# A change to a kernel

A Trainium2 kernel in Tile. Each change is traced through the code before it is run; then its result is given, and at the end why.

## The inputs

From the reference program:

~~~python
kernel_name = 'mk_perceiver_d1_seqx_r2_02f293'
~~~

The reference program's inputs, by name, type and shape:

~~~text
x: float32 [16, 64, 512]
ctx_768: float32 [16, 512, 384]
L0_xattn_Wq: float32 [512, 512]
L0_xattn_Wk: float32 [384, 512]
L0_xattn_Wv: float32 [384, 512]
L0_xattn_Wo: float32 [512, 512]
L0_xattn_bo: float32 [512]
L0_attn_Wq: float32 [512, 512]
L0_attn_Wk: float32 [512, 512]
L0_attn_Wv: float32 [512, 512]
L0_attn_Wf: float32 [16, 512]
L0_attn_Wg1: float32 [32, 512]
L0_attn_Wg2: float32 [512, 32]
L0_attn_ln_w: float32 [512]
L0_attn_Wo: float32 [512, 512]
L0_ffn_gate_w: float32 [512, 8]
L0_ffn_w1: float32 [8, 512, 2048]
L0_ffn_b1: float32 [8, 2048]
L0_ffn_w2: float32 [8, 2048, 512]
L0_ffn_b2: float32 [8, 512]
~~~

## The kernel

This version passes the check below.

~~~python
import math
from contextlib import ExitStack
import concourse.bass as bass
import concourse.tile as tile
from concourse import mybir
from concourse.masks import make_identity, make_upper_triangular
from concourse._compat import with_exitstack
F32 = mybir.dt.float32
F32R = mybir.dt.float32r
I32 = mybir.dt.int32
U32 = mybir.dt.uint32
BF16 = mybir.dt.bfloat16
AF = mybir.ActivationFunctionType
ALU = mybir.AluOpType
AX = mybir.AxisListType
PSUM = bass.MemoryType.PSUM
DRAM = bass.MemoryType.DRAM
P = 128
NB, NQ, D = 16, 64, 512
NL, DC = 512, 384
NH, HD = 8, 64
T = NB * NQ
NT = T // P
KD = D // P
KC = DC // P
KL = NL // P
EPS = 1e-5
NE, NF = 8, 2048
CAPS = [336, 304, 288, 272, 264, 256, 256, 256]
NOVER = -(-(T - min(CAPS)) // P)
SE = T + P
RING = 12
RAW = 6
S4 = 23
S3 = 8
S2 = 11
NPAD = 2
LEAD = 1
FAR = float(1 << 20)
def f32(ap):
    return ap.bitcast(F32)
@with_exitstack
def block(
    ctx: ExitStack,
    tc: tile.TileContext,
    x, ctxT, ctxN, wq, wk, wv, wo, bo,
    gq, gk, gv, wgf, wg2, lnw, go,
    gate, w1, w2, b12,
    out,
):
    nc = tc.nc
    const = ctx.enter_context(tc.tile_pool(name="const", bufs=1))
    dram = ctx.enter_context(tc.tile_pool(name="dram", bufs=1, space=DRAM))
    small = ctx.enter_context(tc.tile_pool(name="small", bufs=3))
    ident = const.tile([P, P], F32, tag="ident", name="ident")
    make_identity(nc, ident)
    mhalf = const.tile([P, 1], F32, tag="mhalf", name="mhalf")
    nc.gpsimd.memset(mhalf, -0.5)
    def lo_of(lo, src, hi, eng=None):
        (eng or nc.vector).tensor_tensor(lo, src, f32(hi), ALU.subtract)
    def mm3(ps, sh, sl, mh, ml, first, last):
        nc.tensor.matmul(ps, sh, mh, start=first, stop=False)
        nc.tensor.matmul(ps, sh, ml, start=False, stop=False)
        nc.tensor.matmul(ps, sl, mh, start=False, stop=last)
    def layernorm(dst, src, eps, key):
        st = small.tile([P, 6], F32, tag="ln_st", name=f"ln_st_{key}")
        nc.vector.bn_stats(st, src)
        mv = small.tile([P, 2], F32, tag="ln_mv", name=f"ln_mv_{key}")
        nc.vector.bn_aggr(mv, st)
        rs = small.tile([P, 1], F32, tag="ln_rs", name=f"ln_rs_{key}")
        nc.gpsimd.tensor_scalar(rs, mv[:, 1:2], eps, None, ALU.add)
        nc.gpsimd.tensor_tensor(rs, rs, mhalf, ALU.pow)
        nc.vector.tensor_scalar(dst, src, mv[:, 0:1], rs, ALU.subtract, ALU.mult)
    iotap = const.tile([P, 2], F32, tag="iotap", name="iotap")
    nc.gpsimd.iota(iotap, pattern=[[0, 2]], base=0, channel_multiplier=1, allow_small_or_imprecise_dtypes=True)
    iota8 = const.tile([P, NE], F32, tag="iota8", name="iota8")
    nc.gpsimd.iota(iota8, pattern=[[1, NE]], base=0, channel_multiplier=0, allow_small_or_imprecise_dtypes=True)
    estart = const.tile([P, NE], F32, tag="estart", name="estart")
    nc.gpsimd.tensor_scalar(estart, iota8, float(SE), None, ALU.mult)
    tri = const.tile([P, P], BF16, tag="tri", name="tri")
    make_upper_triangular(nc, tri, val=1.0, diag=False)
    ones = const.tile([P, P], BF16, tag="ones", name="ones")
    nc.gpsimd.memset(ones, 1.0)
    run = const.tile([P, NE], BF16, tag="run", name="run")
    nc.gpsimd.memset(run, 0.0)
    euler = const.tile([P, 1], F32, tag="euler", name="euler")
    nc.gpsimd.memset(euler, math.e)
    cap = const.tile([P, 64], F32, tag="cap", name="cap")
    nc.gpsimd.memset(cap, 0.0)
    for b in range(2):
        nc.gpsimd.affine_select(
            out=cap[64 * b:64 * b + 64, :], in_=cap[64 * b:64 * b + 64, :], compare_op=ALU.is_ge,
            fill=-1e30, base=0, pattern=[[1, 64]], channel_multiplier=-1)
    reset = const.tile([16, 2, 64], F32, tag="reset", name="reset")
    nc.gpsimd.memset(reset, 1.0)
    nc.gpsimd.memset(reset[:, :, 0:1], 0.0)
    lw = const.tile([P, KD], F32, tag="lw", name="lw")
    nc.sync.dma_start(lw, lnw)
    a_d = [dram.tile([4, P, KC, 512], F32, tag=f"a_d{g}", name=f"a_d{g}") for g in range(4)]
    xs_d = [dram.tile([P, 2, D], F32, tag=f"xs_d{t}", name=f"xs_d{t}") for t in range(NT)]
    x1_d = [dram.tile([P, D], F32, tag=f"x1_d{t}", name=f"x1_d{t}") for t in range(NT)]
    dc_d = [dram.tile([P, 16, 64], F32, tag=f"dc_d{t}", name=f"dc_d{t}") for t in range(NT)]
    g_d = [dram.tile([96, P], F32, tag=f"g_d{t}", name=f"g_d{t}") for t in range(NT)]
    f_d = [dram.tile([2, 16, 64], F32, tag=f"f_d{t}", name=f"f_d{t}") for t in range(NT)]
    xn_d = dram.tile([T, D], F32, tag="xn_d", name="xn_d")
    tab_d = dram.tile([NE * SE, 4], F32, tag="tab_d", name="tab_d")
    main = ctx.enter_context(ExitStack())
    ring = main.enter_context(tc.tile_pool(name="ring", bufs=RING))
    rawp = main.enter_context(tc.tile_pool(name="rawp", bufs=RAW))
    pool3 = main.enter_context(tc.tile_pool(name="pool3", bufs=S3))
    pool4 = main.enter_context(tc.tile_pool(name="pool4", bufs=S4))
    pool2 = main.enter_context(tc.tile_pool(name="pool2", bufs=S2))
    psum = main.enter_context(tc.tile_pool(name="psum", bufs=2, space=PSUM))
    def s4(shape, dt, name):
        return pool4.tile(shape, dt, tag="s4", name=name)
    def s3(shape, dt, name):
        return pool3.tile(shape, dt, tag="s3", name=name)
    def s2(shape, dt, name):
        return pool2.tile(shape, dt, tag="s2", name=name)
    def pst(shape, name):
        return psum.tile(shape, F32, tag="t", name=name, bufs=2)
    def psu(shape, name):
        return psum.tile(shape, F32, tag="u", name=name, bufs=2)
    def psw(shape, name):
        return psum.tile(shape, F32, tag="w", name=name, bufs=4)
    turn = [0]
    def split(hi, lo, raw, pool_share=0):
        nc.scalar.copy(hi, raw)
        turn[0] += 1
        on_pool = pool_share and turn[0] % pool_share == 0
        lo_of(lo, raw, hi, nc.gpsimd if on_pool else nc.vector)
    def stream(src, key, n=512, pool_share=0, scale=None, room=None):
        if room is None:
            c = ring.tile([P, 2, n], F32R, tag="ring", name=f"c_{key}")
        else:
            c = room([P, 2, n], F32R, f"c_{key}")
        r = rawp.tile([P, 512], F32, tag="raw", name=f"r_{key}")
        nc.sync.dma_start(r[:, 0:n], src)
        if scale is not None:
            nc.vector.tensor_scalar(r[:, 0:n], r[:, 0:n], scale, None, ALU.mult)
        split(c[:, 0, 0:n], c[:, 1, 0:n], r[:, 0:n], pool_share)
        return c
    gw = const.tile([P, KD, NE], F32, tag="gw", name="gw")
    GT = 256
    NG = T // GT
    def normed(g):
        xs = [s4([P, KD, GT], F32R, f"pxs_{g}_{i}") for i in range(2)]
        for u in range(GT // P):
            t = g * (GT // P) + u
            xt = s2([P, D], F32, f"pxt_{t}")
            nc.sync.dma_start(xt, x[t * P:(t + 1) * P, :])
            layernorm(xt, xt, EPS, f"a{t}")
            pt = pst([P, KD, P], f"ppt_{t}")
            for k in range(KD):
                nc.tensor.transpose(pt[:, k, :], xt[:, k * P:(k + 1) * P], ident)
            cs = slice(u * P, (u + 1) * P)
            nc.scalar.copy(xs[0][:, :, cs], pt)
            lo_of(xs[1][:, :, cs], pt, xs[0][:, :, cs])
        return xs
    def queries(g, xs):
        qd = [s4([P, 4, GT], F32R, f"qd_{g}_{i}") for i in range(2)]
        ql = [s4([64, 4, GT], F32R, f"ql_{g}_{i}") for i in range(2)]
        for j in range(4):
            pq = psu([P, GT], f"pq_{g}_{j}")
            js = slice(j * P, (j + 1) * P)
            for k in range(KD):
                mm3(pq, wqc[k][:, 0, js], wqc[k][:, 1, js], xs[0][:, k, :], xs[1][:, k, :], k == 0, k == KD - 1)
            for u in range(2):
                i, h = j // 2, 2 * (j % 2) + u
                src = pq[64 * u:64 * u + 64, :]
                nc.scalar.mul(qd[i][0:64, h, :], src, 0.125)
                nc.scalar.mul(qd[i][64:128, h, :], src, 0.125)
                nc.vector.scalar_tensor_tensor(
                    ql[i][:, h, :], src, 0.125, f32(qd[i][0:64, h, :]), ALU.mult, ALU.subtract)
        return qd, ql
    def fold(g, qd, ql, chunks=range(KC)):
        nb = GT // NQ
        for c in chunks:
            st = [s4([P, 2, NH, NQ], F32, f"ast_{g}_{c}_{i}") for i in range(2)]
            cs = slice(c * P, (c + 1) * P)
            for h in range(0, NH, 2):
                pa = psw([P, 2, nb, NQ], f"pa_{g}_{c}_{h}")
                for u in range(2):
                    pf = pa[:, u].rearrange("p b q -> p (b q)")
                    i, hh = (h + u) // 4, (h + u) % 4
                    nc.tensor.matmul(pf, stk[h + u][:, cs], qd[i][:, hh, :], start=True, stop=False)
                    nc.tensor.matmul(pf, stk[h + u][0:64, cs], ql[i][:, hh, :], start=False, stop=True)
                for i in range(2):
                    dst = st[i][:, :, h:h + 2, :].rearrange("p b h q -> p h b q")
                    src = pa[:, :, 2 * i:2 * i + 2, :]
                    if i or h == 0:
                        nc.vector.tensor_copy(dst, src)
                    else:
                        nc.scalar.copy(dst, src)
            for i in range(2):
                nc.sync.dma_start(
                    a_d[g][2 * i:2 * i + 2, :, c, :].rearrange("b p f -> p b f"),
                    st[i].rearrange("p b h q -> p b (h q)"))
    xs = [normed(0)]
    wqc = [stream(wq[:, k, :], f"wq{k}") for k in range(KD)]
    stk = []
    for h in range(NH):
        r = rawp.tile([P, 512], F32, tag="raw", name=f"rawk_{h}")
        nc.sync.dma_start(r[:, 0:DC], wk[:, h, :])
        if h % 2 == 0:
            pair = s4([P, 2, DC], F32R, f"stk_{h}")
        w = pair[:, h % 2, :]
        nc.scalar.copy(w, r[:, 0:DC])
        lo_of(w[64:128, :], r[64:128, 0:DC], w[64:128, :])
        stk.append(w)
    qq = []
    for g in range(NG):
        if g + 1 < NG:
            xs.append(normed(g + 1))
        qq.append(queries(g, xs[g]))
        if g > 0:
            fold(g - 1, *qq[g - 1])
    def load(b, part):
        if b >= NB:
            return
        if part == 0:
            ins[b] = [], [], []
        aa, tt, nn = ins[b]
        if part < KC:
            c = part
            aa.append(stream(a_d[b // 4][b % 4, :, c, :], f"a{b}_{c}"))
            tt.append(stream(ctxT[b, :, c, :], f"t{b}_{c}"))
        else:
            for l in range(KL):
                nn.append(stream(ctxN[b, :, l, :], f"n{b}_{l}", DC, 1, room=s3))
    def resident(src, n, tag):
        ws = []
        for i in range(n):
            w = s4([P, 2, 512], F32R, f"{tag}_{i}")
            r = rawp.tile([P, 512], F32, tag="raw", name=f"raw_{tag}_{i}")
            nc.sync.dma_start(r, src[:, i, :])
            split(w[:, 0, :], w[:, 1, :], r)
            ws.append(w)
        return ws
    def scores(b, hp, aa, tt):
        pss = psu([P, NL], f"s_{b}_{hp}")
        hs = slice(hp * P, (hp + 1) * P)
        for c in range(KC):
            mm3(pss, aa[c][:, 0, hs], aa[c][:, 1, hs], tt[c][:, 0, :], tt[c][:, 1, :], c == 0, c == KC - 1)
        nm = small.tile([P, 1], F32, tag="nm", name=f"nm_{b}_{hp}")
        nc.vector.tensor_reduce(nm, pss, AX.X, ALU.max, negate=True)
        p = s2([P, NL], F32, f"p_{b}_{hp}")
        sm = small.tile([P, 1], F32, tag="sm", name=f"sm_{b}_{hp}")
        nc.scalar.activation(p, pss, AF.Exp, bias=nm, accum_out=sm)
        ri = small.tile([P, 1], F32, tag="ri", name=f"ri_{b}_{hp}")
        nc.vector.reciprocal(ri, sm)
        nc.vector.tensor_scalar(p, p, ri, None, ALU.mult)
        return p
    def transp(b, hp, p, pt):
        pp = pst([P, KL, P], f"t_{b}_{hp}")
        for l in range(KL):
            nc.tensor.transpose(pp[:, l, :], p[:, l * P:(l + 1) * P], ident)
        hs = slice(hp * P, (hp + 1) * P)
        for i in range(2):
            ls = slice(2 * i, 2 * i + 2)
            nc.scalar.copy(pt[i][0][:, :, hs], pp[:, ls, :])
            lo_of(pt[i][1][:, :, hs], pp[:, ls, :], pt[i][0][:, :, hs])
    def ctx_av(b, c, nn, pt, o):
        po = psw([P, NH, NQ], f"o_{b}_{c}")
        pf = po.rearrange("p h q -> p (h q)")
        cs = slice(c * P, (c + 1) * P)
        for l in range(KL):
            mm3(pf, nn[l][:, 0, cs], nn[l][:, 1, cs], pt[l // 2][0][:, l % 2, :], pt[l // 2][1][:, l % 2, :], l == 0, l == KL - 1)
        nc.scalar.copy(o[0][:, :, b % 2, :], po)
        lo_of(o[1][:, :, b % 2, :], po, o[0][:, :, b % 2, :])
    def value_fold(t, oo):
        at = s4([P, 2, KD, P], F32R, f"at_{t}")
        for jj in range(2):
            pv = psw([P, 2, 2, P], f"v_{t}_{jj}")
            for ju in range(2):
                j = 2 * jj + ju
                js = slice(j * P, (j + 1) * P)
                o = pv[:, ju, :, :].rearrange("p a b -> p (a b)")
                for c in range(KC):
                    mh, ml = (oo[c][i][:, 2 * j:2 * j + 2, :, :].rearrange("p h b q -> p (h b q)") for i in range(2))
                    mm3(o, wvs[c][:, 0, js], wvs[c][:, 1, js], mh, ml, c == 0, c == KC - 1)
            for u in range(2):
                us = slice(64 * u, 64 * u + 64)
                js = slice(2 * jj, 2 * jj + 2)
                nc.scalar.copy(at[us, 0, js, :], pv[us, :, u, :])
                lo_of(at[us, 1, js, :], pv[us, :, u, :], at[us, 0, js, :])
        return at
    def project(t, at):
        xt = s2([P, D], F32, f"x_{t}")
        nc.sync.dma_start(xt, x[t * P:(t + 1) * P, :])
        bt = s2([P, D], F32, f"bo_{t}")
        nc.sync.dma_start(bt, bo.partition_broadcast(P))
        nc.gpsimd.tensor_tensor(xt, xt, bt, ALU.add)
        pw = psw([P, D], f"pw_{t}")
        for k in range(KD):
            mm3(pw, at[:, 0, k, :], at[:, 1, k, :], wos[k][:, 0, :], wos[k][:, 1, :], k == 0, k == KD - 1)
        nc.vector.tensor_tensor(xt, pw, xt, ALU.add)
        nc.sync.dma_start(x1_d[t], xt)
        xn = s2([P, D], F32, f"xn_{t}")
        layernorm(xn, xt, EPS, f"b{t}")
        return xn
    def spread(t, xn):
        pt = pst([P, KD, P], f"tx1_{t}")
        for k in range(KD):
            nc.tensor.transpose(pt[:, k, :], xn[:, k * P:(k + 1) * P], ident)
        xs = s4([P, 2, KD, P], F32R, f"xs_{t}")
        nc.scalar.copy(xs[:, 0], pt)
        lo_of(xs[:, 1], pt, xs[:, 0])
        nc.sync.dma_start(xs_d[t], f32(xs).rearrange("p i k q -> p i (k q)"))
        return xs
    def decays(t, xs):
        pf = psw([48, P], f"pf_{t}")
        for k in range(KD):
            mm3(pf, wgs[:, 0, k, :], wgs[:, 1, k, :], xs[:, 0, k, :], xs[:, 1, k, :], k == 0, k == KD - 1)
        g1 = small.tile([96, P], F32R, tag="g1", name=f"g1_{t}", bufs=3)
        for i in range(3):
            nc.scalar.copy(g1[32 * i:32 * i + 32, :], pf[0:32, :])
        lo_of(g1[64:96, :], pf[0:32, :], g1[64:96, :])
        nc.sync.dma_start(g_d[t], f32(g1))
        az = small.tile([16, P], F32, tag="az", name=f"az_{t}", bufs=1)
        nc.scalar.activation(az, pf[32:48, :], AF.Abs)
        nc.scalar.activation(az, az, AF.Exp, scale=-1.0)
        nc.scalar.activation(az, az, AF.Ln, bias=1.0)
        nc.vector.scalar_tensor_tensor(az, pf[32:48, :], 0.0, az, ALU.min, ALU.subtract)
        fc = small.tile([16, P], F32, tag="fc", name=f"fc_{t}", bufs=2)
        nc.vector.tensor_tensor_scan(fc, reset.rearrange("h b t -> h (b t)"), az, 0.0, ALU.mult, ALU.add)
        nc.sync.dma_start(f_d[t].rearrange("b h t -> h b t"), fc.rearrange("h (b t) -> h b t", b=2))
        fb = s4([P, 16, 64], F32, f"fb_{t}")
        for b in range(2):
            nc.sync.dma_start(fb[64 * b:64 * b + 64].rearrange("p h t -> p (h t)"),
                              f_d[t][b].rearrange("h t -> (h t)").partition_broadcast(64))
        return fc, fb
    def decay_mask(t, fc, fb):
        nc.gpsimd.tensor_tensor(fb, fb, cap.unsqueeze(1).to_broadcast([P, 16, 64]), ALU.add)
    def decay_matrix(t, fc, fb):
        pft = psw([P, 16], f"pft_{t}")
        nc.tensor.transpose(pft, fc, ident[0:16, 0:16])
        fs = small.tile([P, 16], F32, tag="fs", name=f"fs_{t}")
        nc.vector.tensor_copy(fs, pft)
        nc.vector.tensor_tensor(fb, fb, fs.unsqueeze(2).to_broadcast([P, 16, 64]), ALU.subtract)
    def decay_exp(t, fc, fb):
        nc.scalar.activation(fb, fb, AF.Exp)
        nc.sync.dma_start(dc_d[t], fb)
    ins = {}
    for i in range(4):
        load(0, i)
    wgs = const.tile([P, 2, KD, 48], F32R, tag="wgs", name="wgs")
    rg = rawp.tile([P, KD, 48], F32, tag="raw", name="raw_wg")
    nc.sync.dma_start(rg, wgf)
    split(wgs[:, 0], wgs[:, 1], rg)
    prev = oo = None
    todo = []
    def later(when, fn):
        todo.append((when, fn))
    def due(when):
        for item in [i for i in todo if i[0] <= when]:
            todo.remove(item)
            item[1]()
    def finish(t, b, oo):
        box = {}
        def put(key, fn):
            def go():
                box[key] = fn()
            return go
        later((b, 1), put("at", lambda: value_fold(t, oo)))
        later((b, 2), put("xn", lambda: project(t, box["at"])))
        w = b + 1 if t < NT - 2 else b + 1 if t < NT - 1 else NB + 3
        later((w, 0), put("xs", lambda: spread(t, box["xn"])))
        w = w if t < NT - 2 else NB + 4
        later((w, 1), put("f", lambda: decays(t, box["xs"])))
        later((w, 3), lambda: decay_mask(t, *box["f"]))
        later((w + 1, 0), lambda: decay_matrix(t, *box["f"]))
        later((w + 1, 2), lambda: decay_exp(t, *box["f"]))
    box = {}
    puts = []
    def sparse_tiles(i, *names):
        for nm in names:
            z = s4([P, 8, 2, 64], F32, f"{nm}{i}")
            nc.gpsimd.memset(z, 0.0)
            pads[nm, i] = z
    def halves(t):
        return [(b, slice(64 * b, 64 * b + 64)) for b in range(2)]
    def front(t):
        def pad(n):
            return pads[n, t % 2]
        def fetch():
            xs = s4([P, 2, KD, P], F32R, f"gxs_{t}")
            nc.gpsimd.dma_start(xs.rearrange("p i k q -> p i (k q)"), xs_d[t])
            g1 = small.tile([96, P], F32R, tag="g1", name=f"gg1_{t}", bufs=3)
            nc.gpsimd.dma_start(g1, g_d[t])
            box["xs", t] = xs
            box["g1", t] = g1
        def dense(name):
            xs = box["xs", t]
            pm = psw([P, D], f"p{name}_{t}")
            for k in range(KD):
                w = glw[name][k]
                mm3(pm, xs[:, 0, k, :], xs[:, 1, k, :], w[:, 0, :], w[:, 1, :], k == 0, k == KD - 1)
            return pm
        def keys():
            pk = dense("gk")
            ks = s2([P, D], F32, f"ks_{t}")
            nc.scalar.activation(ks, pk, AF.Silu)
            k2 = s2([P, D], F32, f"k2_{t}")
            nc.vector.tensor_tensor(k2, ks, ks, ALU.mult)
            ss = small.tile([P, 16], F32, tag="ss", name=f"ss_{t}")
            nc.vector.tensor_reduce(ss, k2.rearrange("p (h e) -> p h e", h=16), AX.X, ALU.add)
            nc.vector.tensor_scalar(ss, ss, 1e-24, None, ALU.max)
            nc.gpsimd.tensor_tensor(ss, ss, mhalf.to_broadcast([P, 16]), ALU.pow)
            kv = ks.rearrange("p (h e) -> p h e", h=16)
            nc.gpsimd.tensor_tensor(kv, kv, ss.unsqueeze(2).to_broadcast([P, 16, 32]), ALU.mult)
            box["ks", t] = ks
        def queries():
            pq = dense("gq")
            qs = s2([P, D], F32, f"qs_{t}")
            nc.scalar.activation(qs, pq, AF.Silu)
            box["qs", t] = qs
        def values():
            dst = pad("vp")
            pm = dense("gv")
            for b, bs in halves(t):
                nc.scalar.activation(dst[bs, :, b, :], pm[bs].rearrange("p (j e) -> p j e", j=8), AF.Silu)
        def gates():
            pg = psw([P, D], f"pg_{t}")
            nc.tensor.matmul(pg, box["g1", t], box["w2s"], start=True, stop=True)
            th = s2([P, 8, 2, 32], F32, f"gth_{t}")
            nc.scalar.activation(th.rearrange("p j h e -> p (j h e)"), pg, AF.Tanh, scale=0.5)
            box["th", t] = th
        return [fetch, keys, queries, values, gates]
    def middle(t):
        def pad(n):
            return pads[n, t % 2]
        def fetch():
            dc = s4([P, 16, 64], F32, f"dc_{t}")
            nc.sync.dma_start(dc, dc_d[t])
            box["dc", t] = dc
        def turn(src, n):
            pt = pst([P, 4, P], f"{n}_{t}")
            for j in range(4):
                nc.tensor.transpose(pt[:, j, :], src[:, j * P:(j + 1) * P], ident)
            return pt
        def turn_q():
            qt = pad("qt").rearrange("p (j u) h t -> p j u h t", u=2)
            pt = turn(box["qs", t], "tq")
            for u in range(2):
                for b in range(2):
                    for h in range(2):
                        rs = slice(64 * b + 32 * h, 64 * b + 32 * h + 32)
                        src = pt[64 * u + 32 * h:64 * u + 32 * h + 32, :, 64 * b:64 * b + 64]
                        if h:
                            nc.scalar.copy(qt[rs, :, u, h, :], src)
                        else:
                            nc.vector.tensor_copy(qt[rs, :, u, h, :], src)
        def turn_k():
            kt = pad("kt").rearrange("p (j u) b t -> p j u b t", u=2)
            pt = turn(box["ks", t], "tk")
            for u in range(2):
                for b, bs in halves(t):
                    src = pt[64 * u:64 * u + 64, :, 64 * b:64 * b + 64]
                    if u:
                        nc.vector.tensor_copy(kt[bs, :, u, b, :], src)
                    else:
                        nc.scalar.copy(kt[bs, :, u, b, :], src)
        def weigh(s):
            kt, dc, qt = pad("kt"), box["dc", t], pad("qt")
            pss = psu([P, 4, P], f"ps_{t}_{s}")
            for j in range(4):
                i = 4 * s + j
                nc.tensor.matmul(pss[:, j, :], kt[:, i].rearrange("p b t -> p (b t)"), qt[:, i].rearrange("p h t -> p (h t)"), start=True, stop=True)
            pa = s2([P, 4, P], F32, f"pa_{t}_{s}")
            nc.vector.tensor_tensor(pa, pss, dc[:, 8 * s:8 * s + 8, :].rearrange("p (j h) t -> p j (h t)", h=2), ALU.mult)
            box["pa", t, s] = pa
        def values(s):
            th, pa, vp = box["th", t], box["pa", t, s], pad("vp")
            if s == 0:
                box["o2", t] = s2([P, 8, 2, 32], F32, f"o2_{t}")
            o2 = box["o2", t]
            po = psu([P, 4, 2, 64], f"po_{t}_{s}")
            for j in range(4):
                i = 4 * s + j
                nc.tensor.matmul(po[:, j].rearrange("p b e -> p (b e)"), pa[:, j, :],
                                 vp[:, i].rearrange("p b e -> p (b e)"), start=True, stop=True)
            for b, bs in halves(t):
                for h in range(2):
                    nc.vector.scalar_tensor_tensor(
                        o2[bs, 4 * s:4 * s + 4, h, :], th[bs, 4 * s:4 * s + 4, h, :], 1.0,
                        po[64 * h:64 * h + 64, :, b, 32 * h:32 * h + 32], ALU.add, ALU.mult)
            if s:
                o = o2.rearrange("p j h e -> p (j h e)")
                layernorm(o, o, 4 * EPS, f"c{t}")
        return [fetch, turn_q, turn_k, lambda: (weigh(0), weigh(1)), lambda: (values(0), values(1))]
    def back(t):
        def turn_o():
            o = box["o2", t].rearrange("p j h e -> p (j h e)")
            pt = pst([P, KD, P], f"to_{t}")
            for k in range(KD):
                nc.tensor.transpose(pt[:, k, :], o[:, k * P:(k + 1) * P], ident)
            ot = s4([P, 2, KD, P], F32R, f"ot_{t}")
            nc.scalar.copy(ot[:, 0], pt)
            lo_of(ot[:, 1], pt, ot[:, 0])
            box["ot", t] = ot
            x1 = s2([P, D], F32, f"x1_{t}")
            nc.sync.dma_start(x1, x1_d[t])
            box["x1", t] = x1
        def close():
            ot, x1 = box["ot", t], box["x1", t]
            pw = psw([P, D], f"pw2_{t}")
            for k in range(KD):
                w = glw["go"][k]
                mm3(pw, ot[:, 0, k, :], ot[:, 1, k, :], w[:, 0, :], w[:, 1, :], k == 0, k == KD - 1)
            nc.vector.tensor_tensor(x1, pw, x1, ALU.add)
            nc.sync.dma_start(out[t * P:(t + 1) * P, :], x1)
            xe = s2([P, D], F32, f"xe_{t}")
            layernorm(xe, x1, EPS, f"d{t}")
            nc.sync.dma_start(xn_d[t * P:(t + 1) * P, :], xe)
            box["xe", t] = xe
        return [turn_o, close]
    def route(t):
        def turn_x():
            xe = box["xe", t]
            pt = pst([P, KD, P], f"tx_{t}")
            for k in range(KD):
                nc.tensor.transpose(pt[:, k, :], xe[:, k * P:(k + 1) * P], ident)
            xt = s2([P, KD, P], F32, f"xt_{t}")
            nc.scalar.copy(xt, pt)
            box["xt", t] = xt
        def choose():
            xt = box["xt", t]
            pl = psw([P, NE], f"pl_{t}")
            for k in range(KD):
                nc.tensor.matmul(pl, xt[:, k, :], gw[:, k, :], start=k == 0, stop=k == KD - 1)
            lg = small.tile([P, NE], F32, tag="lg", name=f"lg_{t}")
            nc.vector.tensor_copy(lg, pl)
            v8 = small.tile([P, 8], F32, tag="v8", name=f"v8_{t}")
            nc.vector.max(v8, lg)
            i8 = small.tile([P, 8], U32, tag="i8", name=f"i8_{t}")
            nc.vector.max_index(i8, v8, lg)
            ix = small.tile([P, 2], F32, tag="ix", name=f"ix_{t}")
            nc.vector.tensor_copy(ix, i8[:, 0:2])
            mk = small.tile([P, 2, NE], F32, tag="mk", name=f"mk_{t}")
            for i in range(2):
                nc.vector.tensor_scalar(mk[:, i, :], iota8, ix[:, i:i + 1], None, ALU.is_equal)
            ms = small.tile([P, NE], BF16, tag="ms", name=f"ms_{t}")
            nc.vector.tensor_tensor(ms, mk[:, 0, :], mk[:, 1, :], ALU.add)
            box["mk", t] = v8, mk, ms
        def place():
            v8, mk, ms = box["mk", t]
            pp = psw([P, NE], f"pp_{t}")
            nc.tensor.matmul(pp, tri, ms, start=True, stop=False)
            nc.tensor.matmul(pp, ones, run, start=False, stop=True)
            pb = small.tile([P, NE], F32, tag="pb", name=f"pb_{t}")
            nc.vector.tensor_tensor(pb, pp, estart, ALU.add)
            sl = small.tile([P, 2, NE], F32, tag="sl", name=f"sl_{t}")
            nc.vector.tensor_tensor(sl, mk, pb.unsqueeze(1).to_broadcast([P, 2, NE]), ALU.mult)
            sf = small.tile([P, 2], F32, tag="sf", name=f"sf_{t}")
            nc.vector.tensor_reduce(sf, sl, AX.X, ALU.add)
            si = small.tile([P, 2], I32, tag="si", name=f"si_{t}")
            nc.vector.tensor_copy(si, sf)
            nc.vector.tensor_tensor(run, run, ms, ALU.add)
            dv = small.tile([P, 1], F32, tag="dv", name=f"dv_{t}")
            nc.vector.tensor_tensor(dv, v8[:, 1:2], v8[:, 0:1], ALU.subtract)
            nc.gpsimd.tensor_tensor(dv, euler, dv, ALU.pow)
            rw = small.tile([P, 2, 4], F32, tag="rw", name=f"rw_{t}")
            nc.vector.tensor_scalar(rw[:, :, 0:2], iotap.unsqueeze(2).to_broadcast([P, 2, 2]), float(t * P), None, ALU.add)
            nc.vector.memset(rw[:, :, 3:4], 0.0)
            dn = small.tile([P, 1], F32, tag="dn", name=f"dn_{t}")
            nc.vector.tensor_scalar(dn, dv, 1.0, None, ALU.add)
            nc.vector.reciprocal(rw[:, 0, 2:3], dn)
            nc.vector.tensor_tensor(rw[:, 1, 2:3], dv, rw[:, 0, 2:3], ALU.mult)
            for i in range(2):
                put = nc.gpsimd.indirect_dma_start(
                    tab_d, bass.IndirectOffsetOnAxis(si[:, i:i + 1], 0), rw[:, i, :], None,
                    bounds_check=NE * SE - 1, oob_is_err=False)
                for other in puts:
                    tc.declare_no_dep(put.ins, other.ins, reason="no two choices share a slot")
                puts.append(put)
        return [turn_x, choose, place]
    def load_gla(n, src, scaled=False, room=None, part=None):
        for k in range(KD) if part is None else [part]:
            c = stream(src[:, k, :], f"{n}{k}", room=room, scale=lw[:, k:k + 1] if scaled else None)
            glw.setdefault(n, []).append(c)
    def load_small():
        nc.sync.dma_start(gw, gate)
        tz = s2([P, NE * SE // P, 4], F32, "tz")
        nc.gpsimd.memset(tz, 0.0)
        nc.gpsimd.memset(tz[:, :, 1:2], FAR)
        nc.sync.dma_start(tab_d.rearrange("(p r) c -> p r c", p=P), tz)
    def load_gate():
        w2r = s2([96, D], F32, "w2r")
        for i in range(3):
            nc.sync.dma_start(w2r[32 * i:32 * i + 32, :], wg2)
        w2s = s2([96, D], F32R, "w2s")
        nc.scalar.copy(w2s, w2r)
        lo_of(w2s[32:64, :], w2r[32:64, :], w2s[32:64, :])
        box["w2s"] = w2s
    glw = {}
    pads = {}
    F = {t: front(t) for t in range(NT)}
    M = {t: middle(t) for t in range(NT)}
    B = {t: back(t) for t in range(NT)}
    R = {t: route(t) for t in range(NT)}
    for c in range(KC):
        later((0, c + 1), lambda c=c: fold(NG - 1, *qq[NG - 1], chunks=[c]))
    later((16, 0), lambda: sparse_tiles(0, "kt", "qt", "vp"))
    later((15, 1), F[0][0])
    later((16, 0), lambda: load_gla("gq", gq))
    later((16, 1), lambda: load_gla("gv", gv))
    later((16, 2), F[0][2])
    later((16, 3), F[0][3])
    later((16, 3), F[0][4])
    later((16, 2), F[1][0])
    for b in range(NB + 1):
        cur = None
        if b < NB:
            aa, tt, nn = ins[b]
            pt = [[s4([P, 2, 512], F32R, f"pt_{b}_{l}_{i}") for i in range(2)] for l in range(2)]
            p = [None] * 4
            cur = (b, nn, pt, p)
        if b == 2:
            wvs = resident(wv, KC, "wvs")
            wos = resident(wo, KD, "wos")
        for hp in range(4):
            if cur is not None:
                p[hp] = scores(b, hp, aa, tt)
            if b == NB and hp == 0:
                F[0][1]()
            if hp == 0 and prev is not None:
                transp(prev[0], 3, prev[3][3], prev[2])
                if prev[0] % 2 == 0:
                    oo = [[s4([P, NH, 2, NQ], F32R, f"oo_{b}_{c}_{i}") for i in range(2)] for c in range(KC)]
            due((b, hp))
            if hp > 0 and prev is not None:
                ctx_av(prev[0], hp - 1, prev[1], prev[2], oo[hp - 1])
            if hp > 0 and cur is not None:
                transp(b, hp - 1, p[hp - 1], pt)
            load(b + 1, hp)
            if b == NB - 1:
                load_gla("gk", gk, part=hp)
                if hp == 3:
                    load_gate()
        if prev is not None and prev[0] % 2:
            finish(prev[0] // 2, b + 1, oo)
        if b == 3:
            load_small()
        prev = cur
    load_gla("go", go, True, s4)
    def do(stage, t, i):
        if 0 <= t < NT:
            stage[t][i]()
    def steps(*items):
        for item in items:
            if item is not None:
                stage, t, i = item
                if 0 <= t < NT:
                    stage[t][i]()
    last = NB
    sparse_tiles(1, "kt", "qt", "vp")
    for s in range(1, NT - 1):
        f, m, k, r = s, s - LEAD, s - LEAD - 1, s - LEAD - 2
        steps((M, m, 0), (M, m, 1), (M, m, 2), (F, f, 1))
        due((last + s, 1))
        steps((M, m, 3), (B, k, 0), (R, r - 1, 2), (F, f, 2))
        due((last + s, 2))
        steps((M, m, 4), (R, r, 0), (F, f + 1, 0), (F, f, 3), (B, k, 1), (R, r, 1), (F, f, 4))
        due((last + s, 3))
    z = NT - 1
    steps((M, z - 1, 0), (M, z - 1, 1), (M, z - 1, 2), (F, z, 1), (M, z - 1, 3), (B, z - 2, 0), (R, z - 4, 2),
          (F, z, 2), (M, z, 0), (M, z - 1, 4), (R, z - 3, 0), (F, z, 4), (M, z, 1), (M, z, 2), (F, z, 3), (R, z - 3, 1),
          (M, z, 3), (B, z - 1, 0), (R, z - 3, 2), (B, z - 2, 1), (M, z, 4), (R, z - 2, 0), (B, z - 1, 1), (R, z - 2, 1), (B, z, 0),
          (R, z - 1, 0), (R, z - 2, 2), (B, z, 1), (R, z - 1, 1), (R, z, 0), (R, z - 1, 2), (R, z, 1), (R, z, 2))
    pc = psu([P, NE], "pc")
    nc.tensor.matmul(pc, ones, run, start=True, stop=True)
    key = const.tile([P, NE], F32, tag="key", name="key")
    nc.vector.scalar_tensor_tensor(key, pc, 8.0, iota8, ALU.mult, ALU.subtract)
    order = const.tile([P, 8], F32, tag="order", name="order")
    nc.vector.max(order, key)
    perm = const.tile([P, 8], U32, tag="perm", name="perm")
    nc.vector.max_index(perm, order, key)
    def rows(r, i):
        return min(P, CAPS[r] - i * P)
    def expert(r):
        return nc.sync.value_load(perm[0:1, r:r + 1], min_val=0, max_val=NE - 1)
    def gather(r, e):
        cap_r, nblk = CAPS[r], -(-CAPS[r] // P)
        tb = small.tile([P, 3, 4], F32, tag="tb", name=f"tb_{r}", bufs=3)
        ti = small.tile([P, 3, 2], I32, tag="ti", name=f"ti_{r}", bufs=3)
        nc.sync.dma_start(tb[:, 0:nblk, :], tab_d[bass.ds(e * SE, nblk * P), :].rearrange("(i p) c -> p i c", p=P))
        nc.vector.tensor_copy(ti[:, 0:nblk, :], tb[:, 0:nblk, 0:2])
        bs = small.tile([P, 1, 20], F32, tag="bs", name=f"bs_{r}", bufs=3)
        nc.sync.dma_start(bs, b12[:, bass.ds(e, 1), :])
        xs = [s4([P, 2, cap_r], F32R, f"exs_{r}_{k}") for k in range(KD)]
        for i in range(nblk):
            n = rows(r, i)
            xg = s2([P, D], F32, f"xg_{r}_{i}")
            nc.gpsimd.indirect_dma_start(
                xg[0:n], None, xn_d, bass.IndirectOffsetOnAxis(ti[0:n, i, 0:1], 0),
                bounds_check=T - 1, oob_is_err=False)
            pt = pst([P, KD, P], f"et_{r}_{i}")
            for k in range(KD):
                nc.tensor.transpose(pt[:, k, 0:n], xg[0:n, k * P:(k + 1) * P], ident[0:n, 0:n])
            cs = slice(i * P, i * P + n)
            for k in range(KD):
                nc.scalar.copy(xs[k][:, 0, cs], pt[:, k, 0:n])
                lo_of(xs[k][:, 1, cs], pt[:, k, 0:n], xs[k][:, 0, cs])
        return tb, ti, bs, xs
    def expert_stream(w, e, fg, name, room=None):
        return [stream(w[bass.ds(e, 1), fg, :, 512 * i:512 * i + 512].rearrange("e p f -> p (e f)"), f"{name}_{i}", room=room)
                for i in range(4)]
    def up(r, fg, w, bs, xs):
        gs = [s3([P, 2, CAPS[r]], F32R, f"gs_{r}_{fg}_{f}") for f in range(4)]
        for f in range(4):
            pu = psu([P, CAPS[r]], f"pu_{r}_{fg}_{f}")
            fs = slice(f * P, (f + 1) * P)
            for k in range(KD):
                mm3(pu, w[k][:, 0, fs], w[k][:, 1, fs], xs[k][:, 0, :], xs[k][:, 1, :], k == 0, k == KD - 1)
            g = s2([P, CAPS[r]], F32, f"g_{r}_{fg}_{f}")
            nc.scalar.activation(g, pu, AF.Gelu, bias=bs[:, 0, 4 * fg + f:4 * fg + f + 1])
            nc.scalar.copy(gs[f][:, 0, :], g)
            lo_of(gs[f][:, 1, :], g, gs[f][:, 0, :])
        return gs
    def down(r, fg, w, gs, py):
        for k in range(KD):
            for f in range(4):
                mm3(py[k], w[f][:, 0, k * P:(k + 1) * P], w[f][:, 1, k * P:(k + 1) * P], gs[f][:, 0, :], gs[f][:, 1, :],
                    fg == 0 and f == 0, fg == 3 and f == 3)
    def combine(r, tb, ti, bs, py):
        yt = [s4([P, 2, CAPS[r]], F32, f"yt_{r}_{k}") for k in range(2)]
        for k in range(KD):
            nc.vector.tensor_scalar(yt[k // 2][:, k % 2], py[k], bs[:, 0, 16 + k:17 + k], None, ALU.add)
        for i in range(-(-CAPS[r] // P)):
            n = rows(r, i)
            pt = pst([P, KD, P], f"ey_{r}_{i}")
            for k in range(KD):
                nc.tensor.transpose(pt[0:n, k, :], yt[k // 2][:, k % 2, i * P:i * P + n], ident)
            y = s2([P, D], F32, f"y_{r}_{i}")
            nc.vector.tensor_scalar(y[0:n], pt[0:n].rearrange("p k q -> p (k q)"), tb[0:n, i, 2:3], None, ALU.mult)
            nc.gpsimd.indirect_dma_start(
                out, bass.IndirectOffsetOnAxis(ti[0:n, i, 1:2], 0), y[0:n], None,
                bounds_check=T - 1, oob_is_err=False, compute_op=ALU.add)
    pend = None
    e = expert(0)
    wu = expert_stream(w1, e, 0, "w1_0_0")
    nxt = e, gather(0, e)
    for r in range(NE):
        e, (tb, ti, bs, xs) = nxt
        py = [psw([P, CAPS[r]], f"py_{r}_{k}") for k in range(KD)]
        for fg in range(4):
            if r + fg > 0:
                wu = expert_stream(w1, e, fg, f"w1_{r}_{fg}")
            gs = up(r, fg, wu, bs, xs)
            if pend is not None:
                down(*pend[0])
                if pend[1] is not None:
                    combine(*pend[1])
            wd = expert_stream(w2, e, fg, f"w2_{r}_{fg}", s4)
            pend = ((r, fg, wd, gs, py), (r, tb, ti, bs, py) if fg == 3 else None)
            if fg == 0 and r + 1 < NE:
                f = expert(r + 1)
                nxt = f, gather(r + 1, f)
    down(*pend[0])
    combine(*pend[1])
    main.close()
    with ExitStack() as ph:
        sb = ph.enter_context(tc.tile_pool(name="pe_sb", bufs=1))
        ps = ph.enter_context(tc.tile_pool(name="pe_ps", bufs=1, space=PSUM))
        caps = sb.tile([P, NE], F32, tag="caps", name="caps")
        for r in range(NE):
            nc.gpsimd.memset(caps[:, r:r + 1], float(8 * CAPS[r]))
        ov = sb.tile([P, NE], F32, tag="ov", name="ov")
        nc.vector.tensor_tensor(ov, order, caps, ALU.subtract)
        need = sb.tile([P, 3, NE], F32, tag="need", name="need")
        nc.vector.tensor_scalar(need[:, 0, :], ov, 0.0, None, ALU.is_gt)
        some = sb.tile([P, 1], F32, tag="some", name="some")
        nc.vector.tensor_reduce(some, need[:, 0, :], AX.X, ALU.add)
        somei = sb.tile([P, 1], I32, tag="somei", name="somei")
        nc.vector.tensor_copy(somei, some)
        over = nc.values_load(somei[0:1, 0:1], min_val=0, max_val=NE)
        with tc.If(over > 0):
            for j in range(1, NOVER):
                nc.vector.scalar_tensor_tensor(need[:, 0, :], ov, float(8 * P * j), need[:, 0, :], ALU.is_gt, ALU.add)
            nc.vector.tensor_copy(need[:, 1, :], perm)
            nc.vector.tensor_scalar(caps, caps, 0.125, None, ALU.mult)
            nc.vector.scalar_tensor_tensor(need[:, 2, :], need[:, 1, :], float(SE), caps, ALU.mult, ALU.add)
            plan = sb.tile([P, 3, NE], I32, tag="plan", name="plan")
            nc.vector.tensor_copy(plan, need)
            with tc.For_i(0, NE, 1) as r:
                blocks = nc.values_load(plan[0:1, 0, bass.ds(r, 1)], min_val=0, max_val=NOVER)
                e = nc.values_load(plan[0:1, 1, bass.ds(r, 1)], min_val=0, max_val=NE - 1)
                row = nc.values_load(plan[0:1, 2, bass.ds(r, 1)], min_val=0, max_val=NE * SE - NOVER * P)
                with tc.For_i(0, blocks, 1) as j:
                    tb = sb.tile([P, 4], F32, tag="tb", name="otb")
                    ti = sb.tile([P, 2], I32, tag="ti", name="oti")
                    nc.sync.dma_start(tb, tab_d[bass.ds(row + j * P, P), :])
                    nc.vector.tensor_copy(ti, tb[:, 0:2])
                    xg = sb.tile([P, D], F32, tag="xg", name="oxg")
                    nc.gpsimd.indirect_dma_start(
                        xg, None, xn_d, bass.IndirectOffsetOnAxis(ti[:, 0:1], 0), bounds_check=T - 1, oob_is_err=False)
                    pt = ps.tile([P, KD, P], F32, tag="t", name="oet")
                    for k in range(KD):
                        nc.tensor.transpose(pt[:, k, :], xg[:, k * P:(k + 1) * P], ident)
                    xt = sb.tile([P, KD, P], F32, tag="oxt", name="oxt")
                    nc.vector.tensor_copy(xt, pt)
                    bs = sb.tile([P, 1, 20], F32, tag="bs", name="obs")
                    nc.sync.dma_start(bs, b12[:, bass.ds(e, 1), :])
                    py = [ps.tile([P, P], F32, tag=f"y{k}", name=f"opy_{k}") for k in range(KD)]
                    for fg in range(4):
                        r1 = sb.tile([P, 1, 2048], F32, tag="r1", name=f"or1_{fg}")
                        nc.sync.dma_start(r1, w1[bass.ds(e, 1), fg].rearrange("e p f -> p e f"))
                        r2 = sb.tile([P, 1, 2048], F32, tag="r2", name=f"or2_{fg}")
                        nc.sync.dma_start(r2, w2[bass.ds(e, 1), fg].rearrange("e p f -> p e f"))
                        g = sb.tile([P, 4, P], F32, tag="g", name=f"og_{fg}")
                        for f in range(4):
                            pu = ps.tile([P, P], F32, tag="u", name=f"opu_{fg}_{f}")
                            for k in range(KD):
                                nc.tensor.matmul(pu, r1[:, 0, 512 * k + P * f:512 * k + P * f + P], xt[:, k, :],
                                                 start=k == 0, stop=k == KD - 1)
                            nc.scalar.activation(g[:, f, :], pu, AF.Gelu, bias=bs[:, 0, 4 * fg + f:4 * fg + f + 1])
                        for k in range(KD):
                            for f in range(4):
                                nc.tensor.matmul(py[k], r2[:, 0, 512 * f + P * k:512 * f + P * k + P], g[:, f, :],
                                                 start=fg == 0 and f == 0, stop=fg == 3 and f == 3)
                    yt = sb.tile([P, KD, P], F32, tag="yt", name="oyt")
                    for k in range(KD):
                        nc.vector.tensor_scalar(yt[:, k, :], py[k], bs[:, 0, 16 + k:17 + k], None, ALU.add)
                    pt2 = ps.tile([P, KD, P], F32, tag="t", name="oey")
                    for k in range(KD):
                        nc.tensor.transpose(pt2[:, k, :], yt[:, k, :], ident)
                    y = sb.tile([P, D], F32, tag="y", name="oy")
                    nc.vector.tensor_scalar(y, pt2.rearrange("p k q -> p (k q)"), tb[:, 2:3], None, ALU.mult)
                    nc.gpsimd.indirect_dma_start(
                        out, bass.IndirectOffsetOnAxis(ti[:, 1:2], 0), y, None,
                        bounds_check=T - 1, oob_is_err=False, compute_op=ALU.add)
def layout(inputs):
    import numpy as np
    def pm(w):
        w = np.asarray(w)
        k = w.shape[0] // P
        return w.reshape(k, P, -1).transpose(1, 0, 2)
    g = {k: np.asarray(v) for k, v in inputs.items()}
    c = g["ctx_768"]
    wkT = g["L0_xattn_Wk"].T.reshape(NH, HD, DC).transpose(1, 0, 2)
    return {
        "x": g["x"].reshape(T, D),
        "ctxT": c.transpose(0, 2, 1).reshape(NB, KC, P, NL).transpose(0, 2, 1, 3),
        "ctxN": c.reshape(NB, KL, P, DC).transpose(0, 2, 1, 3),
        "wq": pm(g["L0_xattn_Wq"]),
        "wk": np.concatenate([wkT, wkT], 0),
        "wv": pm(g["L0_xattn_Wv"]),
        "wo": pm(g["L0_xattn_Wo"]),
        "bo": g["L0_xattn_bo"],
        "gq": pm(g["L0_attn_Wq"].T),
        "gk": pm(g["L0_attn_Wk"].T),
        "gv": pm(g["L0_attn_Wv"].T),
        "wgf": pm(np.concatenate([g["L0_attn_Wg1"], g["L0_attn_Wf"]], 0).T),
        "wg2": g["L0_attn_Wg2"].T,
        "lnw": g["L0_attn_ln_w"].reshape(KD, P).T,
        "go": pm(g["L0_attn_Wo"].T),
        "gate": pm(g["L0_ffn_gate_w"]),
        "w1": g["L0_ffn_w1"].reshape(NE, KD, P, 4, 512).transpose(0, 3, 2, 1, 4).reshape(NE, 4, P, 2048),
        "w2": g["L0_ffn_w2"].reshape(NE, 4, 4, P, D).transpose(0, 1, 3, 2, 4).reshape(NE, 4, P, 2048),
        "b12": np.concatenate(
            [g["L0_ffn_b1"].reshape(NE, 16, P), g["L0_ffn_b2"].reshape(NE, KD, P)], 1).transpose(2, 0, 1),
    }
def kernel(**inputs):
    import numpy as _np
    import concourse.bacc as _bacc
    from concourse.bass_utils import run_bass_kernel_spmd as _run
    nc = _bacc.Bacc("TRN2", target_bir_lowering=False, num_devices=1)
    arrays, args = {}, []
    for name, a in layout(inputs).items():
        a = _np.ascontiguousarray(a)
        arrays[f"in_{name}"] = a
        args.append(nc.dram_tensor(f"in_{name}", a.shape, mybir.dt.from_np(a.dtype), kind="ExternalInput").ap())
    out = nc.dram_tensor("out_0", (T, D), F32, kind="ExternalOutput").ap()
    with tile.TileContext(nc) as tc:
        block(tc, *args, out)
    r = _run(nc, [arrays], core_ids=[0])
    return r.results[0]["out_0"].reshape(NB, NQ, D)
~~~

## The check

Each version is built for the chip and then run in the instruction-level simulator with its race detector on. The run must end, and the outputs must be finite and agree with the reference within bounds. A version can fail by a data race, a semaphore race, a deadlock, NaN or inf, wrong values, a read of memory that it has not written, or a refusal by the build. The simulator fills memory that was never written with NaN and refuses most reads of bytes that still belong to an earlier tile. Tile gives a tile its slot at its first write; tiles of one tag take their slots in the order in which the code first writes them, while other ready work may be reordered; a deadlock over slots is found when the kernel is built.

## Change 1, to the kernel above

~~~diff
--- before.py
+++ after.py
@@ -368,9 +368,10 @@
         later((w, 0), put("xs", lambda: spread(t, box["xn"])))
         w = w if t < NT - 2 else NB + 4
         later((w, 1), put("f", lambda: decays(t, box["xs"])))
-        later((w, 3), lambda: decay_mask(t, *box["f"]))
-        later((w + 1, 0), lambda: decay_matrix(t, *box["f"]))
-        later((w + 1, 2), lambda: decay_exp(t, *box["f"]))
+        u = w + max(0, t - NT + 2)
+        later((u, 3), lambda: decay_mask(t, *box["f"]))
+        later((u + 1, 0 if t < NT - 2 else 2), lambda: decay_matrix(t, *box["f"]))
+        later((w + 1, 2) if t < NT - 2 else (w + 2, 3), lambda: decay_exp(t, *box["f"]))
     box = {}
     puts = []
     def sparse_tiles(i, *names):
~~~

### Trace

1. The single hunk sits in `finish`. It adds `u = w + max(0, t - NT + 2)`. `decay_mask` moves from key `(w, 3)` to `(u, 3)`. `decay_matrix` moves from `(w+1, 0)` to `(u+1, 0 or 2)`. `decay_exp` moves from `(w+1, 2)` to `(w+2, 3)` for t >= NT-2. Touched: `fb` (tag `s4`), `fc` (tag `fc`, bufs=2), `pft` (tag `w`), `fs`, and the DRAM tile `dc_d[t]`.

2. Constants: NT = 1024/128 = 8, NB = 16, `last = NB` = 16. `finish(prev[0] // 2, b + 1, oo)` runs at the end of loop trip 2t+2, so its `b` is 2t+3. For t = 0..5, `max(0, t-6)` = 0, so u = w and the three keys are unchanged. With t=0, w=4, the keys are (4,3), (5,0), (5,2). With t=5, w=14, they are (14,3), (15,0), (15,2).

3. For t = 6 and 7, `w = w if t < NT - 2 else NB + 4` gives w = 20 and `decays` at (20,1).
- t=6: u=20. Mask is at (20,3), matrix at (21,2) (was (21,0)), exp at (22,3) (was (21,2)).
- t=7: u=21. Mask is at (21,3) (was (20,3)), matrix at (22,2), exp at (22,3).

4. Does every item still fire? The tail loop is `for s in range(1, NT - 1)`, so s = 1..6. It calls `due((last + s, 1..3))`, and the last call is `due((22, 3))`. `due` takes `i[0] <= when`, and (22,3) <= (22,3) holds. Both `decay_exp` calls are therefore emitted, and nothing is left in `todo`.

5. Is the chain order kept for each tile? For t=6 it is (20,1), (20,3), (21,2), (22,3). For t=7 it is (20,1), (21,3), (22,2), (22,3). Each is strictly rising, so `fb` is masked, then subtracted, then exponentiated. `box["f"]` exists before its first use.

6. Who writes `dc_d[t]` before its read? The write is `nc.sync.dma_start(dc_d[t], fb)` in `decay_exp`. The read is `nc.sync.dma_start(dc, dc_d[t])` in `middle.fetch`, i.e. `(M, m, 0)`. In the loop m = s-1, so the loop reads tiles 0..5, whose writes were emitted by (15,2). The final `steps` call has z=7 and starts with `(M, z - 1, 0)` = tile 6; `(M, z, 0)` = tile 7 comes later. Both follow `due((22, 3))` in trace order. Tile sees the write first and gives the read a RAW wait on the store's completion.

7. Can tag `fc` with bufs=2 block? `fc_6` and `fc_7` are both written at (20,1), after `fc_5` was last read at (15,0). No later `fc` tile exists, so holding them until (21,2) and (22,2) stalls nobody. `fs` and `pft` are written and read within `decay_matrix`. At (21,2) and (22,2) the preceding `dense("gq")` tile is consumed by its own Silu, so `w` has free slots out of 4.

8. Does the longer life of `fb_6` and `fb_7` overflow `s4` (23 slots)? Permanent holders in the tail:
- pads: 2×3 = 6
- `go` weights via `load_gla("go", go, True, s4)`: 4
- `wgs` is in `const`; `gk`, `gq`, `gv` fill the 12 `ring` slots.

That makes 10. `wvs` (3) and `wos` (4) are last read by `value_fold(7)` at (17,1) and `project(7)` at (17,2). The `oo` tiles and `at_7` end there too. `xs_6` (spread at (16,0)) and `xs_7` (spread at (19,1)) are last read in `decays` at (20,1).

9. Live count at s=5 and s=6, the trips where `fb` now lives longer: 10 permanent, `fb_6` and `fb_7` (12), `dc_m` from (M,m,0) to (M,m,3) (13), `ot_k` from (B,k,0) to (B,k,1) (14), and `gxs_f` plus `gxs_{f+1}` (16). That is at most 16 of 23 in trace order, so each first write finds a slot whose readers were emitted earlier. No cycle forms.

10. Neighbours on the engines. `decay_mask(7)` on GpSimd at (21,3) waits only on the `fb` broadcast DMAs. `decay_matrix` uses a PE transpose of `fc` and DVE ops, all on data produced at (20,1). At (22,3) the two `AF.Exp` calls follow `gates`' Tanh on ScalarE and wait on DVE subtractions emitted earlier. Operands, shapes and engines are unchanged. `pft` is a single transpose into its own PSUM tile, so no accumulation group shares its bank.

11. Weighing. Only t=6 and t=7 change, and their arithmetic order is unchanged. The riskiest access is the load of `dc_d[6]` at the first item of the final `steps`, directly after its store. It is closed by `due((last + s, 3))` at s=6, which equals key (22,3) and emits the store before the load. Slot pressure on `s4` stays at about 16 of 23. The forecast is a pass.

Verdict before the run: it passes the check (chance of passing: 92 in 100).

### Result

The version passed the check.

## Why change 1 passed

A near version produced NaN or inf:

~~~text
NonfiniteError: dc_d6_126 has 131072 nan elements, 100%
~~~

From that version to this one:

~~~diff
--- before.py
+++ after.py
@@ -372,5 +372,5 @@
         later((u, 3), lambda: decay_mask(t, *box["f"]))
         later((u + 1, 0 if t < NT - 2 else 2), lambda: decay_matrix(t, *box["f"]))
-        later((w + 1, 2) if t < NT - 2 else (w + 3, 1), lambda: decay_exp(t, *box["f"]))
+        later((w + 1, 2) if t < NT - 2 else (w + 2, 3), lambda: decay_exp(t, *box["f"]))
     box = {}
     puts = []
~~~

The change only delays the decay chain of tiles 6 and 7. The weak spot is `decay_exp`, the only writer of `dc_d[t]`, which is emitted only when a `due` call reaches its key. The rule comes from the code: `due` runs items with `i[0] <= when`, and its last call is `due((last + s, 3))` at s = 6, that is (22, 3). For t = 6 and 7, `w` is `NB + 4` = 20, so `(w + 2, 3)` is (22, 3). It equals the last key and fires. `nc.sync.dma_start(dc_d[t], fb)` is therefore traced before `(M, z - 1, 0)` and `(M, z, 0)` load `dc_d[6]` and `dc_d[7]`, and Tile orders each load after its store. Mask, matrix and exp keep rising keys for both tiles.

The near version has `(w + 3, 1)` = (23, 1), above every `due` key. Both items stay in `todo`, and neither store is emitted. The first load in the final `steps` reads an unwritten `dc_d[6]`. The message names `dc_d6_126` as 100% NaN, and its count, 131072, equals the tile's 128 × 16 × 64 elements. `dc_d[7]` would be unwritten too (not run, since the error came first).

On a chip. No chip run of this version is shown, and a pass in the simulator leaves that open.

The trace in hindsight. The forecast was right. Steps 4 and 6 decided it: (22, 3) equals the last `due` key, and the store precedes the loads of tiles 6 and 7. One clause of step 10 is false: `decay_matrix` does not work only on data produced at (20,1). Its subtraction reads `fb` as `decay_mask` rewrote it, at (20,3) for tile 6 and at (21,3) for tile 7. Both keys precede the matrix keys, so the verdict is not affected. Step 9's "at most 16 of 23" for `s4` was a hand count of live tiles; the successful build settles that no slot cycle forms.

To carry over. When a change moves the key of deferred work in a `later`/`due` list, compute the new key for the last tiles and compare it with the last `due` call, since an item past it is silently never emitted. Then check that the write is still traced before its reader.
